# A change to a kernel

A Trainium2 kernel in Tile for eight cores. Each change is traced through the code before it is run; then its result is given, and at the end why.

## The inputs

From the reference program:

~~~python
kernel_name = 'mk_seq_preln_d1_jaxref_r4_d73c2d'
_drawn_inputs = setup_float32
def setup_float32(seed: int=0):
    np.random.seed(seed)
    _w = jnp.asarray
    def _L0_attn_setup():
        import jax, jax.numpy as jnp
        import numpy as np
        D_MODEL = 256
        NUM_HEADS = 16
        B, S = (1, 1024)
        key = jax.random.key(0)
        kx, kq, kk, kv, ko = jax.random.split(key, 5)
        std = (1.0 / D_MODEL) ** 0.5
        def trunc(k):
            return std * jax.random.truncated_normal(k, -3.0, 3.0, (D_MODEL, D_MODEL), dtype=jnp.float32)
        return {'x': jax.random.normal(kx, (B, S, D_MODEL), dtype=jnp.float32), 'W_Q': trunc(kq), 'W_K': trunc(kk), 'W_V': trunc(kv), 'W_O': trunc(ko)}
    _L0_attn_in = _L0_attn_setup()
    def _L0_ffn_setup():
        import jax, jax.numpy as jnp
        import numpy as np
        HIDDEN = 256
        MOE_FF = 128
        SHARED_FF = 704
        NUM_EXPERTS = 16
        TOP_K = 2
        NORM_TOPK = True
        key = jax.random.key(0)
        ks = jax.random.split(key, 8)
        s = 0.02
        return {'layer_input': jax.random.normal(ks[0], (1, 512, HIDDEN), dtype=jnp.float32), 'gate_w': jax.random.normal(ks[1], (NUM_EXPERTS, HIDDEN), dtype=jnp.float32) * s, 'w_gate_up': jax.random.normal(ks[2], (NUM_EXPERTS, HIDDEN, 2 * MOE_FF), dtype=jnp.float32) * s, 'w_down': jax.random.normal(ks[3], (NUM_EXPERTS, MOE_FF, HIDDEN), dtype=jnp.float32) * s, 'shared_w_gate': jax.random.normal(ks[4], (SHARED_FF, HIDDEN), dtype=jnp.float32) * s, 'shared_w_up': jax.random.normal(ks[5], (SHARED_FF, HIDDEN), dtype=jnp.float32) * s, 'shared_w_down': jax.random.normal(ks[6], (HIDDEN, SHARED_FF), dtype=jnp.float32) * s, 'shared_gate_w': jax.random.normal(ks[7], (1, HIDDEN), dtype=jnp.float32) * s}
    _L0_ffn_in = _L0_ffn_setup()
    _d = {'L0_attn_x': _L0_attn_in['x'], 'L0_attn_W_Q': _L0_attn_in['W_Q'], 'L0_attn_W_K': _L0_attn_in['W_K'], 'L0_attn_W_V': _L0_attn_in['W_V'], 'L0_attn_W_O': _L0_attn_in['W_O'], 'L0_ffn_gate_w': _L0_ffn_in['gate_w'], 'L0_ffn_w_gate_up': _L0_ffn_in['w_gate_up'], 'L0_ffn_w_down': _L0_ffn_in['w_down'], 'L0_ffn_shared_w_gate': _L0_ffn_in['shared_w_gate'], 'L0_ffn_shared_w_up': _L0_ffn_in['shared_w_up'], 'L0_ffn_shared_w_down': _L0_ffn_in['shared_w_down'], 'L0_ffn_shared_gate_w': _L0_ffn_in['shared_gate_w']}
    _x0 = _d['L0_attn_x']
    _d['L0_attn_x'] = jax.random.normal(jax.random.fold_in(jax.random.key(0), 1), (8, 512, 256), dtype=_x0.dtype)
    del _x0
    return _d
def setup_float32(seed=0):
    import zlib
    import numpy as np
    out = dict(_drawn_inputs(seed))
    spreads = {}
    factors = {'L0_ffn_gate_w': 7.261,
     'L0_ffn_w_gate_up': 6.734,
     'L0_ffn_w_down': 6.73,
     'L0_ffn_shared_w_gate': 4.117,
     'L0_ffn_shared_w_up': 4.06,
     'L0_ffn_shared_w_down': 4.078,
     'L0_ffn_shared_gate_w': 8.0}
    for name, (base, spread) in spreads.items():
        noise = np.random.default_rng([zlib.crc32(name.encode()), seed]).standard_normal(out[name].shape)
        drawn = base * np.exp(spread * noise) if base else spread * noise
        out[name] = jnp.asarray(drawn.astype(out[name].dtype))
    for name, factor in factors.items():
        out[name] = (out[name] * factor).astype(out[name].dtype)
    return out
def setup_inputs():
    return {k: jnp.asarray(v).astype(jnp.bfloat16) for k, v in setup_float32(0).items()}
~~~

## The kernel

This version passes the check below.

~~~python
from contextlib import ExitStack
import concourse.bass as bass
import concourse.tile as tile
from concourse import mybir
from concourse.masks import make_identity
BF = mybir.dt.bfloat16
HF = mybir.dt.float16
F32 = mybir.dt.float32
ALU = mybir.AluOpType
ACT = mybir.ActivationFunctionType
P = 128
S = 512
D = 256
NT = 4
H = 16
E = 16
FF = 704
FB = 6
EPS = 1e-5
DEN_MIN = 1e-20
DEN_MAX = 1e30
BIG = 3.0e38
SILU_FROM = 2
GUARD = 128
FLAG = (0, 16, 0, 0)
def input_shard_spec():
    return {"L0_attn_x": (("core_a", "core_b", "hbm"), None, None)}
class Kernel:
    def __init__(self, tc, ins, outs, ctx):
        self.tc, self.nc, self.ins, self.out = tc, tc.nc, ins, outs[0]
        self.kept = {}
        self.late = []
        self.redo = False
        self.pool = ctx.enter_context(tc.tile_pool(name="main", bufs=1))
        self.wk = ctx.enter_context(tc.tile_pool(name="work", bufs=2))
        self.dram = ctx.enter_context(tc.tile_pool(name="dram", bufs=1, space=bass.MemoryType.DRAM))
        self.ps = ctx.enter_context(tc.tile_pool(name="ps", bufs=1, space=bass.MemoryType.PSUM))
    def sb(self, shape, dt, name):
        if name not in self.kept:
            self.kept[name] = self.pool.tile(shape, dt, name=name)
        return self.kept[name]
    def gu(self, shape, dt):
        return self.ps.tile(shape, dt, name="gu", bufs=2)
    def one(self, shape, dt):
        return self.ps.tile(shape, dt, name="acc", bufs=1)
    def sc(self, shape, dt):
        return self.ps.tile(shape, dt, name="sc", bufs=4)
    def load(self):
        nc, ins, sb = self.nc, self.ins, self.sb
        self.x = sb([P, NT, D], BF, "x")
        nc.sync.dma_start(out=self.x[:], in_=ins["L0_attn_x"][0].rearrange("(i p) d -> p i d", p=P))
        self.wraw = {}
        for k, eng in (("K", nc.scalar), ("Q", nc.scalar), ("V", nc.sync), ("O", nc.sync)):
            t = sb([P, 2, D], BF, "w" + k)
            eng.dma_start(out=t[:], in_=ins["L0_attn_W_" + k].rearrange("(t p) d -> p t d", p=P))
            self.wraw[k] = t
        self.gw = sb([32, D], BF, "gw")
        nc.vector.memset(self.gw[:], 0.0)
        nc.sync.dma_start(out=self.gw[0:E, :], in_=ins["L0_ffn_gate_w"][:, :])
        nc.sync.dma_start(out=self.gw[E : E + 1, :], in_=ins["L0_ffn_shared_gate_w"][:, :])
        self.sgr = sb([P, FB, D], BF, "sgr")
        self.sur = sb([P, FB, D], BF, "sur")
        for t, k in ((self.sgr, "L0_ffn_shared_w_gate"), (self.sur, "L0_ffn_shared_w_up")):
            nc.sync.dma_start(out=t[:, 0:5, :], in_=ins[k][0:640, :].rearrange("(t p) d -> p t d", p=P))
            nc.sync.dma_start(out=t[0:64, 5, :], in_=ins[k][640:FF, :])
        self.sdr = sb([P, 2, FF], BF, "sdr")
        nc.sync.dma_start(out=self.sdr[:], in_=ins["L0_ffn_shared_w_down"].rearrange("(t p) f -> p t f", p=P))
        self.wgu = sb([P, E, 2, 256], BF, "wgu")
        self.wdn = sb([P, E, D], BF, "wdn")
        for q in range(4):
            for e in range(4 * q, 4 * q + 4, 2):
                nc.sync.dma_start(
                    out=self.wgu[:, e : e + 2],
                    in_=ins["L0_ffn_w_gate_up"][e : e + 2].rearrange("e (k p) f -> p e k f", p=P),
                )
            nc.sync.dma_start(
                out=self.wdn[:, 4 * q : 4 * q + 4],
                in_=ins["L0_ffn_w_down"][4 * q : 4 * q + 4].rearrange("e f d -> f e d"),
            )
    def warm(self, n):
        nc = self.nc
        if not hasattr(self, "z"):
            self.z = self.sb([P, 256], BF, "warm")
            nc.vector.memset(self.z[:], 0.0)
        pm = self.ps.tile([P, D], F32, name="acc", bufs=1)
        for _ in range(n):
            nc.tensor.matmul(pm[:], lhsT=self.z[:, 0:P], rhs=self.z[:], start=True, stop=True)
    def constants(self):
        nc, sb = self.nc, self.sb
        self.ident = sb([P, P], BF, "ident")
        make_identity(nc, self.ident[:])
        self.idh = sb([P, P], HF, "idh")
        nc.vector.tensor_copy(self.idh[:], self.ident[:])
        nc.vector.memset(sb([P, 1], BF, "one")[:], 1.0)
        self.mhalf = sb([P, NT], F32, "mhalf")
        nc.vector.memset(self.mhalf[:], -0.5)
        self.eps = sb([P, NT], F32, "eps")
        nc.vector.memset(self.eps[:], EPS)
        self.wqT = sb([P, 2, H, 32], BF, "wqT")
        self.wkT = sb([P, 2, H, 32], BF, "wkT")
        nc.vector.memset(self.wqT[:], 0.0)
        nc.vector.memset(self.wkT[:], 0.0)
        self.vaug = sb([P, NT, H, 17], HF, "vaug")
        nc.vector.memset(self.vaug[:, :, :, 16:17], 1.0)
        self.causal = sb([P, P], BF, "causal")
        nc.gpsimd.memset(self.causal[:], 1.0)
        nc.gpsimd.affine_select(
            out=self.causal[:], in_=self.causal[:], pattern=[[1, P]],
            compare_op=ALU.is_ge, fill=0.0, base=0, channel_multiplier=-1,
        )
        self.sgT = sb([P, 2, FB * P], BF, "sgT")
        self.suT = sb([P, 2, FB * P], BF, "suT")
        self.sdT = sb([P, FB, D], BF, "sdT")
        for t in (self.sgT, self.suT):
            nc.gpsimd.memset(t[:, :, FF:], 0.0)
        nc.gpsimd.memset(self.sdT[64:P, FB - 1, :], 0.0)
        self.rep = [sb([P, 8], F32, f"rep{p}") for p in range(NT)]
        for p in range(NT):
            nc.gpsimd.memset(self.rep[p][:], BIG)
    def stats(self, x, n, tag, between=None):
        nc = self.nc
        st = self.wk.tile([P, n, 6], F32, name=tag + "st")
        mv = self.wk.tile([P, n, 2], F32, name=tag + "mv")
        rs = self.wk.tile([P, n], F32, name=tag + "rs")
        for i in range(n):
            nc.vector.bn_stats(out=st[:, i, :], in_=x[:, i, :])
            if between and i == 1:
                between()
        for i in range(n):
            nc.vector.bn_aggr(out=mv[:, i, :], in_=st[:, i, :])
        nc.gpsimd.tensor_tensor(out=rs[:], in0=mv[:, :, 1], in1=self.eps[:, 0:n], op=ALU.add)
        nc.gpsimd.tensor_tensor(out=rs[:], in0=rs[:], in1=self.mhalf[:, 0:n], op=ALU.pow)
        return mv, rs
    def transposes(self, pt, pieces, ident=None):
        ident = ident or self.ident
        for i, src in pieces:
            r, c = src.shape
            self.nc.tensor.transpose(pt[0:c, i, 0:r], src, ident[0:r, 0:r])
    def ln1(self):
        sb, nc = self.sb, self.nc
        self.stat = [None] * NT
        self.xn = sb([P, NT, D], HF, "xn")
        for lo, hi in ((0, 1), (1, NT)):
            mv, rs = self.stats(self.x[:, lo:hi], hi - lo, f"ln1{lo}", (lambda: self.norm1(0)) if lo else None)
            for i in range(lo, hi):
                self.stat[i] = (mv[:, i - lo, 0:1], rs[:, i - lo : i - lo + 1])
        self.wvT = sb([P, 2, D], BF, "wvT")
        self.woT = sb([P, 2, D], BF, "woT")
        self.qT = [sb([P, 4, P], HF, f"qT{t}") for t in range(NT)]
        self.kT = [sb([P, 4, P], HF, f"kT{t}") for t in range(NT)]
    def norm1(self, t):
        self.nc.vector.tensor_scalar(
            out=self.xn[:, t, :], in0=self.x[:, t, :], scalar1=self.stat[t][0], scalar2=self.stat[t][1],
            op0=ALU.subtract, op1=ALU.mult,
        )
    def qkv_weights(self, k, alloc):
        nc, w = self.nc, self.wraw[k]
        pt = alloc([P, 8, P], BF)
        self.transposes(pt, [(2 * dk + o, w[:, o, dk * P : (dk + 1) * P]) for dk in range(2) for o in range(2)])
        yield
        if k in "QK":
            dst = self.wqT if k == "Q" else self.wkT
            for dk in range(2):
                nc.scalar.copy(
                    dst[:, dk, :, 0:16], pt[:, 2 * dk : 2 * dk + 2, :].rearrange("p t (h e) -> p (t h) e", e=16)
                )
        else:
            dst = self.wvT if k == "V" else self.woT
            nc.scalar.copy(dst[:].rearrange("p a b -> p (a b)"), pt[:, 0:4, :].rearrange("p a b -> p (a b)"))
        yield
    def qkv(self, t):
        nc, xn = self.nc, self.xn
        pt = self.sc([P, 8, P], HF)
        self.transposes(pt, [(dk, xn[:, t, dk * P : (dk + 1) * P]) for dk in range(2)], self.idh)
        yield
        xnT = self.wk.tile([P, 2, P], HF, name="xnT", bufs=4)
        (nc.scalar.copy if t >= 2 else nc.vector.tensor_copy)(xnT[:], pt[:, 0:2, :])
        yield
        for wT, dst in ((self.wkT, self.kT), (self.wqT, self.qT)):
            pm = self.sc([P, 4, P], F32)
            for g in range(4):
                for dk in range(2):
                    nc.tensor.matmul(
                        pm[:, g, :], lhsT=wT[:, dk, 4 * g : 4 * g + 4, :].rearrange("p h e -> p (h e)"),
                        rhs=xnT[:, dk, :], start=dk == 0, stop=dk == 1,
                    )
            if dst is self.qT or t == 1:
                nc.scalar.copy(dst[t][:], pm[:])
            else:
                nc.vector.tensor_copy(dst[t][:], pm[:])
        pm = self.sc([P, S], F32)
        for dk in range(2):
            nc.tensor.matmul(
                pm[:, 0:D], lhsT=xnT[:, dk, :], rhs=self.wvT[:, dk, :], start=dk == 0, stop=dk == 1,
            )
        nc.scalar.copy(self.vaug[:, t, :, 0:16], pm[:, 0:D].rearrange("p (h e) -> p h e", e=16))
        yield
    def gate_weights(self):
        nc = self.nc
        self.gwT = self.sb([P, 2, 32], BF, "gwT")
        pt = self.gu([P, 8, P], BF)
        self.transposes(pt, [(dk, self.gw[:, dk * P : (dk + 1) * P]) for dk in range(2)])
        yield
        nc.vector.tensor_copy(self.gwT[:], pt[:, 0:2, 0:32])
        yield
    def up_weights(self, src, dst, dk):
        pt = self.gu([P, 8, P], BF)
        self.transposes(pt, [(f, src[0 : P if f < 5 else 64, f, dk * P : (dk + 1) * P]) for f in range(FB)])
        yield
        self.nc.vector.tensor_copy(dst[:, dk, 0:FF], pt[:].rearrange("p a b -> p (a b)")[:, 0:FF])
        yield
    def down_weights(self, f0):
        nc = self.nc
        pt = self.gu([P, 8, P], BF)
        self.transposes(
            pt,
            [
                ((f - f0) * 2 + t, self.sdr[:, t, f * P : f * P + (P if f < 5 else 64)])
                for f in range(f0, f0 + 3) for t in range(2)
            ],
        )
        yield
        n = 3 if f0 == 0 else 2
        nc.vector.tensor_copy(
            self.sdT[:, f0 : f0 + n, :].rearrange("p f d -> p (f d)"),
            pt[:, 0 : 2 * n, :].rearrange("p a b -> p (a b)"),
        )
        if f0:
            nc.vector.tensor_copy(self.sdT[0:64, 5, :], pt[0:64, 4:6, :].rearrange("p a b -> p (a b)"))
        yield
    GS = (4, 2, 1, 1)
    def scores(self, p, m):
        nc = self.nc
        nb, gs = p + 1, self.GS[p]
        scs = [self.sc([P, gs, nb, P], F32) for _ in range(4)]
        for gi in range(gs):
            for kt in range(nb):
                for j in range(4):
                    r = slice(32 * j, 32 * j + 32)
                    nc.tensor.matmul(
                        scs[j][:, gi, kt, :], lhsT=self.kT[kt][r, m * gs + gi, :], rhs=self.qT[p][r, m * gs + gi, :],
                        start=True, stop=True,
                    )
        self.pr[p, m] = self.wk.tile([P, 4, gs, nb, P], BF, name="pr", bufs=3)
        self.scs = scs
    def exps(self, p, m, js):
        nc, pr, gs = self.nc, self.pr[p, m], self.GS[p]
        for j in js:
            nc.scalar.activation(out=pr[:, j], in_=self.scs[j][:], func=ACT.Exp, scale=0.25)
            if p == 0:
                nc.vector.tensor_tensor(
                    out=pr[:, j, :, p, :], in0=pr[:, j, :, p, :],
                    in1=self.causal[:].unsqueeze(1).to_broadcast([P, gs, P]), op=ALU.mult,
                )
    def mask(self, p, m, j):
        pr = self.pr[p, m]
        self.nc.gpsimd.affine_select(
            out=pr[:, j : j + 2, :, p, :], in_=pr[:, j : j + 2, :, p, :], pattern=[[0, 2], [0, self.GS[p]], [1, P]],
            compare_op=ALU.is_ge, fill=0.0, base=0, channel_multiplier=-1,
        )
    def values(self, p, m):
        nc = self.nc
        nb, gs = p + 1, self.GS[p]
        if m == 0:
            self.py[p] = self.ps.tile([P, H, 17], F32, name="py", bufs=1)
        py = self.py[p]
        pr = self.pr[p, m]
        for j in range(4):
            for gi in range(gs):
                h = 4 * (m * gs + gi) + j
                for kt in range(nb):
                    nc.tensor.matmul(
                        py[:, h, :], lhsT=pr[:, j, gi, kt, :], rhs=self.vaug[:, kt, h, :],
                        start=m == 0 and j == 0 and gi == 0 and kt == 0, stop=kt == nb - 1, skip_group_check=True,
                    )
    def safe(self, p, py):
        nc = self.nc
        ok = self.wk.tile([P, H], F32, name="ok")
        nc.vector.tensor_scalar(out=ok[:], in0=py[:, :, 16], scalar1=DEN_MAX, scalar2=None, op0=ALU.is_le)
        nc.vector.scalar_tensor_tensor(
            out=self.sb([P, NT, H], BF, "flags")[:, p, :], in0=py[:, :, 16], scalar=DEN_MIN, in1=ok[:],
            op0=ALU.is_ge, op1=ALU.mult,
        )
    def count_safe(self, every):
        nc = self.nc
        pf = self.sc([1, 8], F32)
        nc.tensor.matmul(pf[:], lhsT=self.sb([P, 1], BF, "one")[:], rhs=every[:, :, D], start=True, stop=True)
        yield
        self.count = self.sb([1, 1], mybir.dt.int32, "count")
        nc.vector.tensor_reduce(out=self.count[:], in_=pf[:], axis=mybir.AxisListType.X, op=ALU.min)
        yield
    def subtract_max(self):
        nc, wk = self.nc, self.wk
        kb = self.sb([P, 4], F32, "kb")
        kc = self.sb([P, 1], F32, "kc")
        nc.gpsimd.memset(kb[:], 0.0)
        nc.gpsimd.affine_select(
            out=kb[:], in_=kb[:], pattern=[[-32, 4]], compare_op=ALU.not_equal, fill=64.0, base=-16,
            channel_multiplier=1,
        )
        nc.vector.tensor_reduce(out=kc[:], in_=kb[:], axis=mybir.AxisListType.X, op=ALU.add)
        fut = self.sb([P, P], F32, "future")
        nc.gpsimd.memset(fut[:], 0.0)
        nc.gpsimd.affine_select(
            out=fut[:], in_=fut[:], pattern=[[-1, P]], compare_op=ALU.is_ge, fill=-BIG, base=0, channel_multiplier=1,
        )
        for p in range(NT):
            nb = p + 1
            mm = wk.tile([P, 4, 4, 32], HF, name="mm")
            nc.vector.memset(mm[:], 0.0)
            for g in range(4):
                for j in range(4):
                    r = slice(32 * j, 32 * j + 32)
                    sc = self.sc([P, nb, P], F32)
                    for kt in range(nb):
                        nc.tensor.matmul(
                            sc[:, kt, :], lhsT=self.qT[p][r, g, :], rhs=self.kT[kt][r, g, :], start=True, stop=True
                        )
                    dg = wk.tile([P, P], F32, name="dg")
                    mx = wk.tile([P, 2], F32, name="mx")
                    nc.vector.tensor_tensor(out=dg[:], in0=sc[:, p, :], in1=fut[:], op=ALU.add)
                    nc.vector.tensor_reduce(out=mx[:, 0:1], in_=dg[:], axis=mybir.AxisListType.X, op=ALU.max)
                    if p:
                        nc.vector.tensor_reduce(
                            out=mx[:, 1:2], in_=sc[:, 0:p, :], axis=mybir.AxisListType.XY, op=ALU.max
                        )
                        nc.vector.tensor_tensor(out=mx[:, 0:1], in0=mx[:, 0:1], in1=mx[:, 1:2], op=ALU.max)
                    nc.vector.tensor_scalar(
                        out=mm[:, g, j, 16:17], in0=mx[:, 0:1], scalar1=-1.0 / 64, scalar2=None, op0=ALU.mult
                    )
            pt = self.sc([P, 4, P], HF)
            self.transposes(
                pt, [(g, mm[:, g].rearrange("p a b -> p (a b)")) for g in range(4)], self.idh
            )
            nc.vector.tensor_tensor(out=self.qT[p][:], in0=self.qT[p][:], in1=pt[:], op=ALU.add)
        for t in range(NT):
            nc.vector.tensor_scalar(
                out=self.kT[t][:], in0=self.kT[t][:], scalar1=kc[:], scalar2=None, op0=ALU.add
            )
    def once_more(self, send, store):
        self.redo = True
        self.subtract_max()
        for p in range(NT):
            for m in range(4 // self.GS[p]):
                self.scores(p, m)
                self.exps(p, m, range(4))
                if p:
                    self.mask(p, m, 0)
                    self.mask(p, m, 2)
                self.values(p, m)
            for _ in self.chain(p):
                pass
            for u in range(len(self.UNITS)):
                self.gate(p, u)
                self.up(p, u)
                self.flush()
                self.down(p, u, 0)
                self.down(p, u, 1)
            send(p)
        for p in range(NT):
            store(p)
        self.redo = False
    def chain(self, p):
        nc, wk = self.nc, self.wk
        py = self.py[p]
        alloc = self.one if p == 0 else self.sc
        if not self.redo and p < NT - 1:
            self.safe(p, py)
        rd = wk.tile([P, H], F32, name="rd")
        nc.vector.reciprocal(out=rd[:], in_=py[:, :, 16])
        yn = wk.tile([P, H, 16], HF, name="yn")
        nc.vector.tensor_tensor(
            out=yn[:], in0=py[:, :, 0:16], in1=rd[:].unsqueeze(2).to_broadcast([P, H, 16]), op=ALU.mult
        )
        yield
        yf = yn[:].rearrange("p h e -> p (h e)")
        pt = alloc([P, 4, P], HF)
        self.transposes(pt, [(dk, yf[:, dk * P : (dk + 1) * P]) for dk in range(2)], self.idh)
        yield
        yT = wk.tile([P, 2, P], HF, name="yT")
        nc.vector.tensor_copy(yT[:], pt[:, 0:2, :])
        yield
        po = alloc([P, D], F32)
        for g in range(2):
            nc.tensor.matmul(po[:], lhsT=yT[:, g, :], rhs=self.woT[:, g, :], start=g == 0, stop=g == 1)
        yield
        x1 = self.sb([P, 1, D], F32, f"x1_{p}")
        nc.vector.tensor_tensor(out=x1[:, 0, :], in0=po[:], in1=self.x[:, p, :], op=ALU.add)
        mv, rs = self.stats(x1, 1, "ln2")
        yield
        xh = wk.tile([P, D], HF, name="xh")
        nc.vector.tensor_scalar(
            out=xh[:], in0=x1[:, 0, :], scalar1=mv[:, 0, 0:1], scalar2=rs[:, 0:1], op0=ALU.subtract, op1=ALU.mult
        )
        yield
        pt = alloc([P, 4, P], HF)
        self.transposes(pt, [(dk, xh[:, dk * P : (dk + 1) * P]) for dk in range(2)], self.idh)
        yield
        xT = self.sb([P, 2, P], HF, f"xT_{p}")
        nc.vector.tensor_copy(xT[:], pt[:, 0:2, :])
        w2 = self.sb([P, 2], F32, f"w2_{p}")
        cB = self.sb([P, E, P], BF, f"cB_{p}")
        self.st[p] = (x1, xT, w2, cB)
        yield
        pl = alloc([P, 32], F32)
        for i in range(2):
            nc.tensor.matmul(pl[:], lhsT=xT[:, i, :], rhs=self.gwT[:, i, :], start=i == 0, stop=i == 1)
        yield
        lg = wk.tile([P, 32], F32, name="lg")
        top = wk.tile([P, 8], F32, name="top")
        mr = wk.tile([P, E], F32, name="mr")
        th = wk.tile([P, 2], F32, name="th")
        tn = wk.tile([P, 1], F32, name="tn")
        m1 = wk.tile([P, E], F32, name="m1")
        cb = wk.tile([P, E], BF, name="cb")
        f = 0.5 if p < SILU_FROM else 1.0
        nc.vector.tensor_copy(lg[:], pl[:])
        nc.vector.max(out=top[:], in_=lg[:, 0:E])
        nc.vector.tensor_tensor(out=lg[:, E + 1 : E + 2], in0=top[:, 1:2], in1=top[:, 0:1], op=ALU.subtract)
        nc.scalar.activation(out=th[:], in_=lg[:, E : E + 2], func=ACT.Tanh, scale=0.5)
        nc.vector.tensor_copy(self.rep[p][:, 0:2], top[:, 0:2])
        nc.vector.match_replace(out=mr[:], in_to_replace=self.rep[p][:], in_values=lg[:, 0:E], imm_value=-BIG)
        yield
        nc.vector.tensor_scalar(
            out=w2[:], in0=th[:], scalar1=0.5 * f, scalar2=0.5 * f, op0=ALU.mult, op1=ALU.add
        )
        nc.vector.tensor_scalar(out=tn[:], in0=th[:, 1:2], scalar1=-f, scalar2=None, op0=ALU.mult)
        nc.vector.tensor_scalar(
            out=mr[:], in0=mr[:], scalar1=-BIG, scalar2=w2[:, 1:2], op0=ALU.is_equal, op1=ALU.mult
        )
        nc.vector.tensor_scalar(
            out=m1[:], in0=lg[:, 0:E], scalar1=top[:, 0:1], scalar2=tn[:, 0:1], op0=ALU.is_equal, op1=ALU.mult
        )
        nc.vector.tensor_tensor(out=cb[:], in0=mr[:], in1=m1[:], op=ALU.add)
        yield
        if p == 0:
            pb = self.sc([P, 4, P], F32)
            for e in range(4):
                nc.tensor.matmul(
                    pb[:, e, :], lhsT=cb[:, e : e + 1].to_broadcast([P, P]), rhs=self.ident[:], start=True, stop=True
                )
            nc.scalar.copy(cB[:, 0:4, :], pb[:])
        e0 = 0 if p else 4
        pc = alloc([P, 4, P], BF)
        self.transposes(pc, [(0, cb[:])])
        yield
        cT = wk.tile([E, P], BF, name="cT")
        nc.vector.tensor_copy(cT[:], pc[0:E, 0, :])
        if f"cd_{p}" not in self.kept:
            self.kept[f"cd_{p}"] = self.dram.tile([E, P], BF, name=f"cd_{p}")
        cd = self.kept[f"cd_{p}"]
        nc.sync.dma_start(out=cd[:], in_=cT[:])
        nc.sync.dma_start(out=cB[:, e0:], in_=cd[e0:].partition_broadcast(P))
        yield
    UNITS = [("s", 0, 3), ("s", 3, 3)] + [("e", e, 4) for e in range(0, E, 4)]
    def up_mm(self, p, u, gi, part=None):
        kind, b, n = self.UNITS[u]
        xT = self.st[p][1]
        ps = (self.sc if p >= SILU_FROM and u % 2 else self.gu)([P, 4, P], F32)
        for i in part or range(n):
            for dk in range(2):
                if kind == "s":
                    w = (self.sgT, self.suT)[gi][:, dk, (b + i) * P : (b + i + 1) * P]
                else:
                    w = self.wgu[:, b + i, dk, gi * P : (gi + 1) * P]
                self.nc.tensor.matmul(ps[:, i, :], lhsT=w, rhs=xT[:, dk, :], start=dk == 0, stop=dk == 1)
        return ps
    def gate(self, p, u):
        kind, b, n = self.UNITS[u]
        g = self.up_mm(p, u, 0)
        t = self.wk.tile([P, 4, P], BF, name="t", bufs=4)
        if p < SILU_FROM:
            tg = self.wk.tile([P, 4, P], HF, name="tg", bufs=2)
            self.nc.scalar.activation(out=tg[:, 0:n], in_=g[:, 0:n], func=ACT.Tanh, scale=0.5)
            self.nc.vector.scalar_tensor_tensor(
                out=t[:, 0:n], in0=tg[:, 0:n], scalar=1.0, in1=g[:, 0:n], op0=ALU.add, op1=ALU.mult
            )
        else:
            self.nc.scalar.activation(out=t[:, 0:n], in_=g[:, 0:n], func=ACT.Silu)
        if kind == "e" and p == NT - 1:
            tc = self.wk.tile([P, 4, P], BF, name="tc", bufs=3)
            self.nc.vector.tensor_tensor(out=tc[:], in0=t[:], in1=self.st[p][3][:, b : b + 4, :], op=ALU.mult)
            t = tc
        self.t[p, u] = t
    def up(self, p, u):
        nc = self.nc
        kind, b, n = self.UNITS[u]
        t = self.t[p, u]
        if p == NT - 1 and u == len(self.UNITS) - 1:
            self.h[p, u] = h = [self.wk.tile([P, 2, P], BF, name=f"h{i}", bufs=1) for i in range(2)]
            for i in range(2):
                ups = self.up_mm(p, u, 1, range(2 * i, 2 * i + 2))
                nc.vector.tensor_tensor(
                    out=h[i][:], in0=ups[:, 2 * i : 2 * i + 2], in1=t[:, 2 * i : 2 * i + 2], op=ALU.mult
                )
            return
        ups = self.up_mm(p, u, 1)
        h = self.wk.tile([P, 4, P], BF, name="h", bufs=4)
        self.h[p, u] = h
        if kind == "s" or p == NT - 1:
            nc.vector.tensor_tensor(out=h[:, 0:n], in0=ups[:, 0:n], in1=t[:, 0:n], op=ALU.mult)
            return
        cu = self.wk.tile([P, 4, P], BF, name="cu", bufs=3)
        nc.vector.tensor_tensor(out=cu[:], in0=ups[:], in1=self.st[p][3][:, b : b + 4, :], op=ALU.mult)
        self.late.append((h, t, cu))
    def flush(self):
        for h, t, cu in self.late:
            for i in (0, 2):
                self.nc.gpsimd.tensor_tensor(
                    out=h[:, i : i + 2], in0=t[:, i : i + 2], in1=cu[:, i : i + 2], op=ALU.mult
                )
        self.late = []
    def down(self, p, u, half):
        nc, wk = self.nc, self.wk
        x1, xT, w2, cB = self.st[p]
        kind, b, m = self.UNITS[u]
        h = self.h[p, u]
        if b == 0 and half == 0:
            self.acc = self.ps.tile([P, D], F32, name="py" if p >= 2 and kind == "s" else "acc", bufs=1)
        acc = self.acc
        n = FB if kind == "s" else E
        for i in (range(0, 2), range(2, m))[half]:
            wd = self.sdT[:, b + i, :] if kind == "s" else self.wdn[:, b + i, :]
            hi = h[i // 2][:, i % 2, :] if isinstance(h, list) else h[:, i, :]
            nc.tensor.matmul(acc[:], lhsT=hi, rhs=wd, start=b + i == 0, stop=b + i == n - 1)
        if half == 1 and kind == "s" and b + m == FB:
            self.r = self.sb([P, D], F32, f"r{p % 2}")
            nc.vector.scalar_tensor_tensor(
                out=self.r[:], in0=acc[:], scalar=w2[:, 0:1], in1=x1[:, 0, :], op0=ALU.mult, op1=ALU.add
            )
        if half == 1 and kind == "e" and b + m == E:
            ob = self.ob[p] = self.sb([P, D + FLAG[p]], BF, f"ob_{p}")
            nc.vector.tensor_tensor(out=ob[:, 0:D], in0=acc[:], in1=self.r[:], op=ALU.add)
def kernel(tc, ins, outs):
    nc = tc.nc
    with ExitStack() as ctx:
        k = Kernel(tc, ins, outs, ctx)
        k.py, k.st, k.ob, k.pr, k.h, k.t = {}, {}, {}, {}, {}, {}
        every = [k.sb([P, 8, D + FLAG[p % NT]], BF, f"every_{p}") for p in range(2 * NT)]
        cc = ctx.enter_context(
            tc.collective(replica_groups=[list(range(8))], shared_outs=[e[:] for e in every], sems=2 * NT)
        )
        ctx.enter_context(tc.manual_schedule())
        k.warm(18)
        k.load()
        k.constants()
        nc.vector.memset(k.sb([P, D + FLAG[1]], BF, "ob_1")[:], 0.0)
        k.ln1()
        gens = {}
        def go(name):
            if name not in gens:
                kind, i = name[:-1], name[-1]
                gens[name] = {
                    "w": lambda: k.qkv_weights(i, k.sc if i == "V" else k.gu),
                    "q": lambda: k.qkv(int(i)),
                    "gw": lambda: k.gate_weights(),
                    "sg": lambda: k.up_weights(k.sgr, k.sgT, int(i)),
                    "su": lambda: k.up_weights(k.sur, k.suT, int(i)),
                    "sd": lambda: k.down_weights(3 * int(i)),
                    "c": lambda: k.chain(int(i)),
                    "k": lambda: k.count_safe(every[1]),
                }[kind]()
            next(gens[name])
        def do(text):
            for w in text.split():
                if w == "W":
                    k.warm(4)
                elif w == "S":
                    k.safe(3, k.py[3])
                elif w == "F":
                    fl = k.sb([P, D + FLAG[1]], BF, "ob_1")
                    nc.vector.tensor_reduce(
                        out=fl[:, D : D + 1], in_=k.sb([P, NT, H], BF, "flags")[:], axis=mybir.AxisListType.XY, op=ALU.min
                    )
                elif w[0] in "ABEMn":
                    {
                        "A": k.scores,
                        "B": k.values,
                        "E": lambda p, m, j=None: k.exps(p, m, range(4) if j is None else (j, j + 1)),
                        "M": k.mask,
                        "n": k.norm1,
                    }[w[0]](*(int(i) for i in w[1:]))
                else:
                    go(w)
        incs = {}
        def send(i):
            incs[i] = cc.remote_dma_broadcast_einops(
                every[i][:], k.ob[i % NT][:], remote_sem=cc.sems[i], repeat="R p f -> S p R f"
            )
        def store(i):
            p = i % NT
            cc.wait_inc(cc.sems[i], incs[i], acquire=[every[i][:]])
            nc.sync.dma_start(
                out=k.out[:, p * P : (p + 1) * P, :].rearrange("r p d -> p r d"), in_=every[i][:, :, 0:D]
            )
        do("wK wK wQ wQ q0 wV q0 wV gw0 gw0 n1 q0 q1 q1 wO wO A00 E00 n2 n3 q1 sg0 sg1 B00")
        do("c0 sg0 A10 E10 W c0 c0 sg1 c0 su0 su1 M100 M102 c0 su0 A11 E11 su1 sd0 c0 c0 sd0 B10 c0 sd1 c0 M110 M112 sd1")
        NU = 6
        N = 2 * NU * NT
        LAG = 4
        pre, side, post = ({n: [] for n in range(-4, N + 9)} for _ in range(3))
        side[0] += ["q2", "q3", "q2", "q3", "c0", "B11"]
        pre[1] += ["c0"]
        side[1] += ["q2"]
        side[2] += ["c0", "q3"]
        pre[3] += ["c0"]
        for p, start, gap in ((2, 4, 2), (3, 12, 3)):
            for m in range(4):
                n = start + gap * m
                side[n] += [f"A{p}{m}", f"E{p}{m}0"]
                pre[n + 1] += [f"E{p}{m}2", f"M{p}{m}0"]
                pre[n + gap - 1].append(f"M{p}{m}2")
                side[n + 3].append(f"B{p}{m}")
        steps = (pre, side, pre, side, pre, side, side, pre, side, pre, side, side, pre)
        for p, when in (
            (1, [2, 3, 4, 5, 6, 6, 7, 8, 9, 10, 10, 11, 12]),
            (2, [14, 14, 15, 16, 17, 17, 19, 20, 20, 21, 21, 22, 23]),
            (3, [25, 26, 27, 27, 28, 28, 29, 30, 30, 31, 31, 32, 33]),
        ):
            for where, n in zip(steps, when):
                where[n].append(f"c{p}")
        pre[25].append("S")
        pre[26].append("F")
        side[42].append("k0")
        pre[43].append("k0")
        sent = []
        for n in range(N + LAG):
            do(" ".join(pre[n]))
            k.flush()
            if n >= LAG:
                p, u = divmod((n - LAG) // 2, NU)
                k.down(p, u, (n - LAG) % 2)
                if u == NU - 1 and (n - LAG) % 2:
                    send(p)
                    sent.append((n, p))
            if sent and (n >= sent[0][0] + 6 or n == N + LAG - 1):
                store(sent.pop(0)[1])
            if n < N:
                p, u = divmod(n // 2, NU)
                (k.up if n % 2 else k.gate)(p, u)
            do(" ".join(side[n]))
            do(" ".join(post[n]))
        count = nc.values_load(
            k.count[0:1, 0:1], min_val=0, max_val=P, skip_runtime_bounds_check_because="a count of partitions, only compared"
        )
        with tc.If(count < GUARD):
            k.once_more(lambda p: send(NT + p), lambda p: store(NT + p))
~~~

## The check

Each version is built for the chip and then run in the instruction-level simulator with its race detector on. The run must end, and the outputs must be finite and agree with the reference within bounds. A version can fail by a data race, a semaphore race, a deadlock, NaN or inf, wrong values, a read of memory that it has not written, or a refusal by the build. The simulator fills memory that was never written with NaN and refuses most reads of bytes that still belong to an earlier tile. Tile gives a tile its slot at its first write; tiles of one tag take their slots in the order in which the code first writes them, while other ready work may be reordered; a deadlock over slots is found when the kernel is built.

## Change 1, to the kernel above

~~~diff
--- before.py
+++ after.py
@@ -598,28 +598,26 @@
         NU = 6
         N = 2 * NU * NT
         LAG = 4
-        pre, side, post = ({n: [] for n in range(-4, N + 9)} for _ in range(3))
+        pre, mid, side = ({n: [] for n in range(N + LAG)} for _ in range(3))
         side[0] += ["q2", "q3", "q2", "q3", "c0", "B11"]
         pre[1] += ["c0"]
         side[1] += ["q2"]
-        side[2] += ["c0", "q3"]
+        side[2] += ["c0"]
         pre[3] += ["c0"]
-        for p, start, gap in ((2, 4, 2), (3, 12, 3)):
-            for m in range(4):
-                n = start + gap * m
+        side[3] += ["q3"]
+        for p, halves in ((2, (4, 6, 8, 10)), (3, (12, 16, 18, 22))):
+            for m, n in enumerate(halves):
                 side[n] += [f"A{p}{m}", f"E{p}{m}0"]
-                pre[n + 1] += [f"E{p}{m}2", f"M{p}{m}0"]
-                pre[n + gap - 1].append(f"M{p}{m}2")
+                pre[n + 1] += [f"E{p}{m}2", f"M{p}{m}0", f"M{p}{m}2"]
                 side[n + 3].append(f"B{p}{m}")
-        steps = (pre, side, pre, side, pre, side, side, pre, side, pre, side, side, pre)
         for p, when in (
-            (1, [2, 3, 4, 5, 6, 6, 7, 8, 9, 10, 10, 11, 12]),
-            (2, [14, 14, 15, 16, 17, 17, 19, 20, 20, 21, 21, 22, 23]),
-            (3, [25, 26, 27, 27, 28, 28, 29, 30, 30, 31, 31, 32, 33]),
+            (1, "p2 s3 p4 s5 p6 s6 m8 p9 s9 p10 s10 m12 p13"),
+            (2, "p14 s14 p15 s15 p16 s16 s17 p18 s19 p20 s20 s21 p22"),
+            (3, "p26 s27 p28 s28 p29 s29 s30 p31 s31 p32 s32 s33 p34"),
         ):
-            for where, n in zip(steps, when):
-                where[n].append(f"c{p}")
-        pre[25].append("S")
+            for w in when.split():
+                {"p": pre, "s": side, "m": mid}[w[0]][int(w[1:])].append(f"c{p}")
+        pre[26].append("S")
         pre[26].append("F")
         side[42].append("k0")
         pre[43].append("k0")
@@ -638,8 +636,7 @@
             if n < N:
                 p, u = divmod(n // 2, NU)
                 (k.up if n % 2 else k.gate)(p, u)
-            do(" ".join(side[n]))
-            do(" ".join(post[n]))
+            do(" ".join(mid[n] + side[n]))
         count = nc.values_load(
             k.count[0:1, 0:1], min_val=0, max_val=P, skip_runtime_bounds_check_because="a count of partitions, only compared"
         )
~~~

### Trace

1. The diff, in order.
 - Lists: `pre, side, post` over -4..56 become `pre, mid, side` over 0..51.
 - Third step of `q3` moves from `side[2]` to `side[3]` (sc tiles, `kT[3]`, `qT[3]`, `vaug`).
 - Scores of p=3 move from n=12,15,18,21 to 12,16,18,22; p=2 stays at 4,6,8,10. `M{p}{m}2` goes to `pre[n+1]`.
 - The chain steps of p=1,2,3 get new places, two of them in `mid` (sc, py tags).
 - `S` moves from `pre[25]` to `pre[26]`.
 - The loop's tail runs `mid[n] + side[n]`, and `post` goes.

2. List bounds. `for n in range(N + LAG)` runs 0..51. The largest index used is 43 (`pre[43]`), and halves reach 22+3=25. No key is missing. `post` was filled nowhere, so nothing goes with it.

3. Generator counts. `chain` yields 13 times: norm, transpose, copy yT, po, x1 with stats, xh, transpose, copy xT, pl, lg/top, cb, pc, cT with DMA. The strings hold 13 words for p=1 (p2 s3 p4 s5 p6 s6 m8 p9 s9 p10 s10 m12 p13), 13 for p=2 and 13 for p=3. `c0` gets 9 in the prologue, then side0, pre1, side2, pre3: 13. `qkv` yields 3 times, and q3 is called twice in `side[0]` and once in `side[3]`. No StopIteration.

4. q3. Are `kT[3]`, `qT[3]`, `vaug[:,3]` written before use? Written at side 3; first use is A30 at side 12 and B30 at side 15. A20 at side 4 needs only t=0..2, and q2's last step is at side 1. `xnT` has `bufs=4`, one for each t, so a longer life takes no other slot. In side 3 the words are q3 then c1 step 2: three pm tiles, each with its reader in the same step, then pt. Closed.

5. Scores, exps, masks, values. `side[n]` gets A and E0; `pre[n+1]` gets E2, M0, M2 in that order. M2 writes `pr[:, 2:4]`, which E2 has filled two words earlier, and B at `side[n+3]` reads after it. B places: p=2 at 7,9,11,13; p=3 at 15,19,21,25. The `pr` tag has 3 slots, first written in order at 4,6,8,10,12,16,18,22. At 10 the fourth takes the slot of (2,0), read at 7; at 12 that of (2,1), read at 9; at 16 that of (2,2), read at 11; at 22 that of (3,0), read at 15. Every release is written earlier.

6. The py tag, one bank. py[1]: B11 at side 0, read by c1 step 1 at pre 2. py[2]: first written by B20 at side 7, last by B23 at side 13, read at pre 14. py[3]: first written by B30 at side 15, last by B33 at side 25, read by c3 step 1 and `S` at pre 26. The next user is `down(2,0,0)`, whose n-4=24 gives n=28. Is S still before F? `pre[26]` is filled by the chain loop, then `S`, then `F`, so flags column 3 is written before the reduce. F writes `ob_1[:, D]` at pre 26; `send(1)` follows the down of n-4=23, n=27. Closed.

7. Does chain output exist in time? st[1] is set at pre 9, and `gate(1,0)` runs at n=12. cB_1 is issued at pre 13, and the first reader is up(1,2) at n=17. st[2]: pre 18 against n=24; cB_2: pre 22 against 29. st[3]: pre 31 against 36; cB_3: pre 34 against gate(3,2) at 40. w2 of p=1 is written at side 10 and first used outside the chain in the down at n=19. All in order.

8. The sc tag, 4 banks, held spans. Most chain allocations sit in a side list with the reader in the next pre: c1 s3/p4, s5/p6, s9/p10; c2 s14/p15, s15/p16, s17/p18, s19/p20, s21/p22; c3 s27/p28, s28/p29, s30/p31, s31/p32, s33/p34. Scores are at 4,6,8,10,12,16,18,22, none in those side lists. Side 6, 10 and 16 hold A plus a chain step, but those steps (xh, cb, xh) allocate no PSUM. The two left are m8 and m12.

9. m8. c1 step 7 writes pt in one sc bank; then A22 in `side[8]` wants four, so one score tile waits for pt's release. The reader, `nc.vector.tensor_copy(xT[:], pt[:, 0:2, :])`, is written later, in `pre[9]`, after E222, M220 and M222. Is that a cycle? VectorE, before that copy, holds the work of gate(0,4) at n=8, whose matmuls stand ahead of m8 on TensorE. E222 is ScalarE and the masks are GpSimd, so neither stands before the copy on VectorE. The copy needs only the pt transposes, already ahead of the scores, and xh, made at side 6. So it completes, the bank is freed, and the scores go on; E220, E222 and the masks follow. No VectorE instruction between needs a matmul behind the stalled score. Had the copy been placed after `up` at n=9, that would be different; `do(pre[n])` comes first.

10. m12. pc of c1 takes one bank; A30 wants four. The reader `cT` copy is in `pre[13]`, again with only E300, E302 and masks, on other engines, between. VectorE's earlier work is the gate(1,0) product at n=12, whose matmuls precede m12. GpSimd's flush at 13 comes behind the masks, and its users are later downs. No cycle.

11. Bank sharing. The four score streams use different row groups, and the PSUM skill page says row tiles must not share a bank at once; each j has its own `sc` tile and so its own bank. The bank taken over from pt was written by full transposes and read by VectorE first, so its release orders it. gu 2 + acc 1 + sc 4 + py 1 still fills 8 banks.

12. acc. c0's pc is written at side 2 and read at pre 3; `down(0,0,0)` takes acc at n=4. Unchanged. Sends, stores and `k0` keep their places, and `incs` is set by send before store.

13. Work tiles with 2 slots (lg, th, cb, yn, rd): c1 step 1 at pre 2 runs beside c0's steps 12 and 13, two chains at most; c2 starts at 14 after c1 ends at 13, c3 at 26 after c2 at 22. Closed.

14. Forecast: nothing numeric alters, and every producer stays ahead of its consumer. The riskiest new access is A22's fourth score tile, waiting for the bank of the transpose written in `mid[8]`; the xT copy in `pre[9]`, ahead of that step's `up`, closes it. A build that could not let that copy pass the waiting score would be the remaining way to fail. A pass is expected.

Verdict before the run: it passes the check (chance of passing: 83 in 100).

### Result

The version passed the check.

## Why change 1 passed

A near version read memory that it had not written, or went out of bounds:

~~~text
concourse.bass_interp.WorkerFailure: Worker process crashed during simulation: 3 (exit code 1), 4 (exit code 1), 6 (exit code 1), 7 (exit code 1)
Worker 3 raised RuntimeError: Attempt to read data for psum tensor py_1106 (id: 95) accessed memory that's potentially conflicting with
- py_821 (line 265, id: 69)
(The other workers' errors are in this exception's `raised`, and on stderr.)
~~~

From that version to this one:

~~~diff
--- before.py
+++ after.py
@@ -618,5 +618,5 @@
             for w in when.split():
                 {"p": pre, "s": side, "m": mid}[w[0]][int(w[1:])].append(f"c{p}")
-        pre[25].append("S")
+        pre[26].append("S")
         pre[26].append("F")
         side[42].append("k0")
~~~

The place most easily broken is the safety check of the last query block. `S` calls `k.safe(3, k.py[3])`, which reads `py[:, :, 16]` for all 16 heads. For p=3, `GS` is 1, so call m of `values` writes heads 4m to 4m+3, and heads 12 to 15 come only from `B33`. The new tuple `(12, 16, 18, 22)` with `side[n + 3]` puts `B33` in `side[25]`, one step later than the old spacing, whose 21+3 gave `side[24]`.

`pre[25]` runs before `side[25]`; `pre[26]` runs after it. So `pre[26].append("S")` reads a full tile, and stands before `F`, which reduces the flags.

The near version kept `pre[25].append("S")`. Its read of `py_1106` met bytes of `py_821`: these are py[3], which `S` reads, and py[2], the tile before it in the one slot of `py` (`bufs=1`), since heads 12 to 15 of py[3] were unwritten. The deciding rule is the check's, which the message shows at work: most reads of bytes still belonging to an earlier tile are refused, and this VectorE read was one.

The other tight place is pool space. Tiles written in `mid[8]` and `mid[12]` hold an `sc` bank while four score tiles are wanted; their readers in `pre[9]` and `pre[13]` need nothing behind those scores.

The trace in hindsight. The forecast was right. Step 6 decided it: `B33` at side 25, `S` at pre 26, `F` after it, as the code gives. Step 14 ranked A22's fourth bank as riskiest, while the near version broke at the place step 6 had closed.

Step 10 is false in "GpSimd's flush at 13 comes behind the masks, and its users are later downs": `late` is empty then. `up(0,5)` at n=11 is flushed at n=12, and `up(1,0)`, a shared unit, comes after the flush and adds nothing. The conclusion holds without it.

The pass settles the slot doubts of steps 9 and 10 for the build; timing on a chip is not run.

To carry over. When a schedule change delays the last writer of a tile filled in parts, recompute that writer's step and check that every whole-tile reader, flag checks included, comes after it.
